# A change to a kernel

A Trainium2 kernel in raw Bass for eight cores. Each change is traced through the code before it is run; then its result is given, and at the end why.

## The inputs

From the reference program:

~~~python
kernel_name = 'mk_vit_tower_postln_d1_tok_img256_r4_b70ae5'
~~~

The reference program's inputs, by name, type and shape, before any split over the cores:

~~~text
x: float32 [128, 64, 64, 3]
L0_tok_fc0_w: float32 [3, 32]
L0_tok_fc0_b: float32 [32]
L0_tok_sw0: float32 [32, 32, 20, 20]
L0_tok_cw0: float32 [32, 32]
L0_tok_cb0: float32 [32]
L0_tok_sw1: float32 [32, 32, 20, 20]
L0_tok_cw1: float32 [32, 32]
L0_tok_cb1: float32 [32]
L0_tok_sw2: float32 [32, 32, 20, 20]
L0_tok_cw2: float32 [32, 32]
L0_tok_cb2: float32 [32]
L0_tok_sw3: float32 [32, 32, 20, 20]
L0_tok_cw3: float32 [32, 32]
L0_tok_cb3: float32 [32]
L0_tok_fc1_w: float32 [32, 64]
L0_tok_fc1_b: float32 [64]
L0_tok_fc2_w: float32 [64, 1]
L0_tok_fc2_b: float32 [1]
L0_attn_Wk: float32 [64, 64]
L0_attn_Wv: float32 [64, 64]
L0_attn_Wr: float32 [64, 64]
L0_attn_Wo: float32 [64, 64]
L0_attn_Wk_ffn: float32 [64, 256]
L0_attn_Wv_ffn: float32 [256, 64]
L0_attn_Wr_ffn: float32 [64, 64]
L0_attn_g1: float32 [64]
L0_attn_b1: float32 [64]
L0_attn_g2: float32 [64]
L0_attn_b2: float32 [64]
L0_attn_spatial_decay: float32 [64]
L0_attn_spatial_first: float32 [64]
L0_ffn_W1: float32 [64, 256]
L0_ffn_b1: float32 [256]
L0_ffn_Wg: float32 [256, 8]
L0_ffn_bg: float32 [8]
L0_ffn_Wd: float32 [8, 256, 64]
L0_ffn_bd: float32 [8, 64]
~~~

## The kernel

This version passes the check below. Parts that the changes do not touch are left out, as marked.

~~~python
from contextlib import ExitStack
import numpy as np
import concourse.bass as bass
from concourse import mybir
F32 = mybir.dt.float32
ALU = mybir.AluOpType
ACT = mybir.ActivationFunctionType
AX = mybir.AxisListType
B, HW, CH, MODES, LAYERS = 128, 64, 32, 20, 4
G = 16
CORES = B // G
PAIRS, QUADS = G // 2, G // 4
J = 4
OCTS = PAIRS // J
OCT = 2 * HW * HW
KR = 2 * MODES
HID, E = 256, 8
T64, CT = HW, HW
TOK, TILES = G * HW // 2, G * HW // 128
TAIL_W = (("ident", 128), ("wk", 128), ("wv", 128), ("wr", 128), ("wo", 128), ("wr_f", 128), ("wk_f", 2 * HID), ("w1", 2 * HID),
          ("wv_f", 2 * CT), ("wg", 2 * E), ("wd", 2 * E * CT), ("b1m", 2), ("bd", TOK), ("bg", TILES * E), ("rank", TILES * E),
          ("g1", 1), ("b1", 1), ("g2", 1), ("b2", 1), ("decay", 1), ("first", 1), ("eps", 1))
TAIL_WORDS = sum(words for name, words in TAIL_W)
NEG = -1e38
FC2_COLS = 15 + 32
FC = 128 + FC2_COLS
W_MODES = list(range(0, MODES, 2)) + list(range(1, MODES, 2))
def dft_tables():
# ... lines 29 to 36 left out
    for i in range(2):
        over_h[i, :, 0, 0], over_h[i, :, 0, 1] = cos, -sin
        over_h[i, :, 1, 0], over_h[i, :, 1, 1] = sin, cos
        rows = back_h[64 * i:64 * i + KR].reshape(4, 2, 5, 2, 2, 4, 8)
        c6, s6 = (a.T.reshape(4, 5, 4, 2, 8).transpose(0, 1, 3, 2, 4) for a in (cos, sin))
        rows[:, 0, :, :, 0], rows[:, 1, :, :, 0] = c6, -s6
        rows[:, 0, :, :, 1], rows[:, 1, :, :, 1] = s6, c6
        back_w[64 * i:64 * i + MODES, i], back_w[64 * i + 32:64 * i + 32 + MODES, i] = (twice * cos.T)[W_MODES], (-twice * sin.T)[W_MODES]
    for i in range(J):
        for odd in range(2):
            over_w[i, :, odd, 0, :, i // 2, i % 2], over_w[i, :, odd, 1, :, i // 2, i % 2] = cos[:32, odd::2], -sin[:32, odd::2]
    return {"t_over_w": over_w.reshape(128, J * KR), "t_over_h": over_h.reshape(128, 2 * KR),
# ... lines 49 to 51 left out
            "t_bias": np.concatenate([np.eye(128), np.tile(np.arange(128) % CH == 24, (128, 1))], axis=1)}
def build(nc, t, out):
    with ExitStack() as ctx:
        def sem(name):
            return ctx.enter_context(nc.semaphore(name))
        MODE_WORDS = CH // 2 * KR * G + 2 * 5 * MODES * CH
        fc0_w = ctx.enter_context(nc.sbuf_tensor("fc0_parts", [128, 256], F32))[:, :]
        WORDS = 53208 - 256 - MODE_WORDS
        arena = ctx.enter_context(nc.sbuf_tensor("arena", [128, WORDS], F32))
        with nc.sbuf_tensor("modes", [128, MODE_WORDS], F32) as modes:
            pass
        parts = ctx.enter_context(nc.sbuf_tensor("parts", [128, MODE_WORDS], F32))
        ps = ctx.enter_context(nc.psum_tensor("ps", [128, 8, 512], F32))
        top = [0]
        def take(n):
            top[0] += n
            assert top[0] <= WORDS, top
            return arena[:, top[0] - n:top[0]]
# ... lines 70 to 75 left out
        TW = 4096
        T = [take(TW), take(TW)]
        XT = take(4096)
        GEL = ([T[i // 4][:, 1024 * (i % 4):1024 * (i % 4) + 1024] for i in range(8)]
# ... lines 80 to 82 left out
        Z = arena[:, top[0] - 8192:top[0]]
        Y = modes[:, 0:CH // 2 * KR * G]
        VW = MODES * CH
        V = [T[0][:, VW * g:VW * g + VW] for g in range(5)] + [Y[:, 8192 + VW * g:8192 + VW * g + VW] for g in range(3)]
        ZS = [Y[:, 0:8192], Z]
        SW = 5 * 8 * CH
        stage = take(SW)
        SF = 5 * MODES * CH
        S = modes[:, MODE_WORDS - 2 * SF:MODE_WORDS - SF]
        W = [take(8 * 128) for a in range(5)] + [T[1][:, a * 1024:(a + 1) * 1024] for a in range(4)] + [T[0][:, 2560:3584]]
        W_ALL = arena[:, top[0] - 5 * 1024:top[0]]
# ... lines 94 to 97 left out
        XQ = MODE_WORDS - SF
# ... lines 99 to 103 left out
        SLOTS = 4
# ... lines 105 to 108 left out
        NCONST = 4
        consts, biases_loaded, quads_loaded, layer_w = (sem(n) for n in ("consts", "biases_loaded", "quads_loaded", "layer_w"))
        gated = sem("gated")
        xin_loaded = [sem(f"xin_loaded{i}") for i in range(SLOTS)]
        fc0_loaded, fc0_summed, fc0_negated, bias_sb, bias_ps, ones_loaded = (
            sem(n) for n in ("fc0_loaded", "fc0_summed", "fc0_negated", "bias_sb", "bias_ps", "ones_loaded"))
        xq_ready, fold0_ps, x0_ps, x0_dve, idle_ready = (sem(n) for n in ("xq_ready", "fold0_ps", "x0_ps", "x0_dve", "idle_ready"))
        x_ready = sem("x_ready")
        halves_sb, halves_dve, t_sb, y_ps, y_sb = (sem(n) for n in ("halves_sb", "halves_dve", "t_sb", "y_ps", "y_sb"))
        f2_ps, xt_sb = sem("f2_ps"), sem("xt_sb")
        staged, w_spread, a_spread = [sem(f"staged{i}") for i in range(3)], sem("w_spread"), sem("a_spread")
        mix_ps, s_sb = sem("mix_ps"), sem("s_sb")
        v_loaded, v_first = [sem(f"v_loaded{i}") for i in range(PAIRS)], sem("v_first")
        z_ps, z_dve, o_ps = sem("z_ps"), sem("z_dve"), sem("o_ps")
        fc_loaded = sem("fc_loaded")
        fc1_ps, g_sb, fc2_ps, ht_sb = (sem(n) for n in ("fc1_ps", "g_sb", "fc2_ps", "ht_sb"))
        tp_ps, c_ps = sem("tp_ps"), sem("c_ps")
        tail_loaded, stored, dve_step, var_in, std_in = (sem(n) for n in ("tail_loaded", "stored", "dve_step", "var_in", "std_in"))
        ln_in, hT_sb, kvr_ps, y_in, wo_ps = sem("ln_in"), sem("hT_sb"), sem("kvr_ps"), sem("y_in"), sem("wo_ps")
        kf_ps, r2_ps, relu_sb, kk_sb, vf_ps = sem("kf_ps"), sem("r2_ps"), sem("relu_sb"), sem("kk_sb"), sem("vf_ps")
        w1_ps, hid_sb, hid_lo_sb, wd_split, lg_ps = (sem(n) for n in ("w1_ps", "hid_sb", "hid_lo_sb", "wd_split", "lg_ps"))
        prod_sb, ex_ps, gates_in, gT_ps, gT_sb = sem("prod_sb"), sem("ex_ps"), sem("gates_in"), sem("gT_ps"), sem("gT_sb")
        bd_ps, bd_sb, v_in, sig_sb, scan_in = sem("bd_ps"), sem("bd_sb"), sem("v_in"), sem("sig_sb"), sem("scan_in")
        top_in, past_in, p_in, exp_sb, logits_in = sem("top_in"), sem("past_in"), sem("p_in"), sem("exp_sb"), sem("logits_in")
        centred, summed, prod_act, new_v_in = sem("centred"), sem("summed"), sem("prod_act"), sem("new_v_in")
        pool_y, x1_in, hx_in, out_ready = sem("pool_y"), sem("x1_in"), sem("hx_in"), sem("out_ready")
        block = ctx.enter_context(nc.Block())
        def bank(i):
            return ps[:, i, :]
        Y_RING, F2_PAIRS, S_RING, Z_PAIRS = (4, 5, 6, 7), (0, 2), (4, 5, 6, 7), (4, 6)
        OUT_PAIRS, LAST_PAIRS = (0, 2) * 6 + (4, 6, 0, 2), (0, 2) * 8
        UNITS = ((0, 0, 0), (0, 1, 0), (0, 2, 0), (0, 0, 1), (0, 3, 0), (0, 1, 1), (1, 0, 0), (0, 2, 1),
                 (1, 1, 0), (0, 3, 1), (1, 2, 0), (1, 0, 1), (1, 3, 0), (1, 1, 1), (1, 2, 1), (1, 3, 1))
        HID_RING, EX_RING, TP_BANKS = (0, 1, 2, 4), (3, 5, 6), ((0, 7), (6, 0), (6, 0))
        WARM_FIRST, WARM_SECOND = 3, 4
        WARM = (4, 0, 11, 3, 1, 4, 1, 1)
        FC_ORDER = tuple(range(0, 12, 2)) + tuple(range(1, 12, 2)) + tuple(range(12, 32))
        FC1_PAIRS, FC2_BANK = (4, 6) * 3 + (0, 2) + (4, 6, 2) * 8, 0
        def fc_block(n):
            return G * (n % 2) + n // 2
        def r(ap):
            return ap.bitcast(mybir.dt.float32r)
        def out_pair(l, n):
            return (LAST_PAIRS if l == LAYERS - 1 else OUT_PAIRS)[n]
        def bank8(i):
            return ps[:, i, :].rearrange("p (h w) -> p h w", h=8)
        def load_x(eng):
            for s in range(SLOTS):
                src = t["x"][s // 2, :, 2048 * (s % 2):2048 * (s % 2) + 2048].rearrange("p (q f) -> q p f", q=4)
                eng.dma_start(xq[:, 512 * s:512 * s + 512], src).then_inc(xin_loaded[s], 16)
        def x0_half(s, i, half):
            h0 = 32 * (s % 2) + 16 * half
            return x[:, s // 2 * OCT:(s // 2 + 1) * OCT].rearrange("p (h i w) -> p i h w", h=HW, i=2)[:, i, h0:h0 + 16, :]
        def x0_psum(g, half):
            b = X0_BANKS[g] + 2 * half
            return ps[:, b:b + 2, :].rearrange("p b (h w) -> p (b h) w", w=HW)
        def xcols(c, i):
            o, k = divmod(c, 8)
            return x[:, o * OCT:(o + 1) * OCT].rearrange("p (h i w) -> p i h w", h=HW, i=2)[:, i, 8 * k:8 * k + 8, :]
        ACT_SPREADS = {7: 4, 12: 6}
        POOL_SPREADS = {n: i + 1 for i, n in enumerate(n for n in range(15) if n not in ACT_SPREADS)}
        def x_rows(l, u, hh):
            last = max(n for n, (o, k, i) in enumerate(UNITS) if (o, i) == divmod(u, 2) and k // 2 == hh)
            return (l - 1) * 32 + 24 + 2 * (last + 1)
        FOLDS = [(u, hh) for u in range(2) for hh in range(2)] + [(u, hh) for hh in range(2) for u in (2, 3)]
        TURNS = (0, 1, 2, 3, 4, 6, 5, 7)
        DVE_FOLDS = (12, 13)
        def half_sums(eng, ops, l, q, done):
            e, odd = l * 16 + q, q % 2
            u, hh = FOLDS[q // 2]
            if q >= 6:
                eng.wait_ge(t_sb, l * 16 + 2 * TURNS.index((q - 6) // 2) + q % 2 + 1)
            else:
                eng.wait_ge(t_sb, l * 16)
            eng.wait_ge(x_ready, x_rows(l, u, hh))
            src = x[:, u // 2 * OCT:(u // 2 + 1) * OCT].rearrange(
                "p (h i v w) -> p i v h w", h=HW, i=2, v=2)[:, u % 2, :, 32 * hh:32 * hh + 32, :]
            ops.tensor_tensor(halves[e % 6].rearrange("p (h w) -> p h w", w=32), src[:, 0], src[:, 1],
                              ALU.subtract if odd else ALU.add).then_inc(done, 1)
        def spread(n, by_act=False):
            tt, a = divmod(n, 5)
            Q = 4 if tt < 2 else 2
# ... lines 191 to 200 left out
        def s_part(s, tt, a):
            return s[:, a * 640:a * 640 + 640].rearrange("p (o y) -> p o y", o=CH)[:, :, 8 * tt:min(8 * tt + 8, MODES)]
        def z_pair(n):
            return Z_PAIRS[n % 2]
        def z_turn(n):
            g, oh = divmod(n, 2)
            j0 = 4 * (g // 2 % 2) + g % 2
            dst = ZS[g // 4].rearrange("p (h j o e) -> p j o h e", h=16, j=8, e=2)
            return dst[:, j0:j0 + 3:2, 16 * oh:16 * oh + 16], ps[:, z_pair(n):z_pair(n) + 2, :]
        def load_v(eng, g, c0=0, c1=VW, loaded=None, sides=(0, 1)):
            for kk in sides:
                p0 = 4 * (g // 2) + 2 * kk + g % 2
                src = S[p0:p0 + 113:16, :].rearrange("p (a f) -> p a f", a=5)[:, :, c0:c1]
                eng.dma_start(V[g][64 * kk:64 * kk + KR, c0:c1], src).then_inc(loaded or v_loaded[g], 16)
        tail_w = W_ALL[:, 0:TAIL_WORDS]
        c0, cut = 0, {}
        for name, words in TAIL_W:
            cut[name] = tail_w[:, c0:c0 + words]
            c0 += words
        bufs = [x[:, TOK * i:TOK * i + TOK] for i in range(2 * G)]
        (dev, hT, decay_t, v_sb, r_sb, top_now, carry_e, new_e, past_e, now_e,
         past_p, now_v, den, x1, hx, r2_sb, vf_sb, moe, res) = bufs[:19]
        new_v = moe
        kk, hid = x[:, 19 * TOK:23 * TOK], x[:, 23 * TOK:27 * TOK]
        o_all, q_all, p_all = (x[:, 27 * TOK + (TOK + 8) * i:27 * TOK + (TOK + 8) * i + TOK + 1] for i in range(3))
        hid_hi, hid_lo, wd_hi, wd_lo = (parts[:, i:i + n] for i, n in ((0, 2048), (2048, 2048), (MODE_WORDS - SF, 1024), (MODE_WORDS - SF + 1024, 1024)))
        PROD, POOL_SUMS = (E + 1) * CT, TILES - 2
        ACT_PRODUCTS = (3, 6)
        prod = [Z[:, PROD * k:PROD * k + PROD] for k in range(TILES)]
        prod_all = Z[:, 0:PROD * TILES]
        stats = [Z[:, PROD * TILES + 64 * i:PROD * TILES + 64 * i + 64] for i in range(9)]
        bn, mv, rstd = stats[0][:, 0:6 * TILES], stats[1][:, 0:2 * TILES], stats[2][:, 0:TILES]
        lg, gate, pmax, psum_e = stats[3], stats[4], stats[5][:, 0:TILES], stats[6][:, 0:TILES]
        spare, exps = stats[7], stats[8]
        gT = Z[:, PROD * TILES + 640:PROD * TILES + 768]
        def starts(ap):
            return ap.rearrange("p (q t) -> p q t", t=T64)[:, :, 0:1]
        def by_row(ap):
            return ap.rearrange("p (m h) -> p h m", h=4)
        def by_tile(ap):
            return ap.rearrange("p (h m) -> p h m", h=4)
        def part(ap, h):
            return ap[:, 128 * h:128 * h + 128]
        def products(n):
            acts = len([m for m in ACT_PRODUCTS if m <= n])
            return (prod_act, acts) if n in ACT_PRODUCTS else (prod_sb, n + 1 - acts)
        def gated_tile(n):
            return 2 * (n % 4) + n // 4
        def tail_tensor(pe):
            mm = nc.tensor.matmul
            def keep_warm(n):
                for _ in range(n):
                    mm(bank(3), cut["ident"], cut["wd"][:, 0:TOK], start=True, stop=True)
            def turn(i, src):
                for h in range(4):
                    pe.wait_ge(ln_in, 2 * i + h // 2 + 1)
                    ins = nc.tensor.transpose(part(bank(TP_BANKS[i][h // 2]), h % 2), part(src, h), cut["ident"])
                    if h % 2:
                        ins.then_inc(tp_ps, 1)
            def hidden(w, filled):
                for i in range(2):
                    for m in range(2):
                        c = HID * i + 128 * m
                        mm(bank(HID_RING[2 * i + m]), cut[w][:, c:c + 128], hT, start=True, stop=True).then_inc(filled, 1)
            pe.wait_ge(tail_loaded, 16)
            keep_warm(WARM[0])
            turn(0, dev)
            keep_warm(WARM[1])
            pe.wait_ge(hT_sb, 2)
            for b, w in ((1, "wk"), (2, "wv"), (4, "wr")):
                mm(bank(b), cut[w], hT, start=True, stop=True).then_inc(kvr_ps, 1)
            keep_warm(WARM[2])
            pe.wait_ge(y_in, 1)
            for h in range(4):
                mm(part(bank(5), h), by_row(past_p)[:, h], cut["wo"], start=True, stop=True).then_inc(wo_ps, 1)
            keep_warm(WARM[3])
            turn(1, dev)
            keep_warm(WARM[4])
            pe.wait_ge(hT_sb, 4)
            hidden("wk_f", kf_ps)
            for h in range(4):
                mm(part(bank(7), h), part(hT, h), cut["wr_f"], start=True, stop=True).then_inc(r2_ps, 1)
            for i in range(2):
                pe.wait_ge(kk_sb, 2 * i + 2)
                for h in range(4):
                    for m in range(2):
                        c = 64 * (2 * h + i)
                        f = TOK * (2 * i + m)
                        ins = mm(bank(5)[:, c:c + 64], part(kk[:, f:f + TOK], h), cut["wv_f"][:, 64 * m:64 * m + 64],
                                 start=m == 0, stop=m == 1)
            ins.then_inc(vf_ps, 1)
            keep_warm(WARM[5])
            turn(2, dev)
            keep_warm(WARM[6])
            pe.wait_ge(hT_sb, 6)
            hidden("w1", w1_ps)
            keep_warm(WARM[7])
            for i in range(2):
                pe.wait_ge(hid_sb, 2 * i + 2)
                for h in range(4):
                    for m in range(2):
                        k, f = 2 * h + i, TOK * (2 * i + m)
                        ins = mm(bank(7)[:, E * k:E * k + E], part(hid[:, f:f + TOK], h), cut["wg"][:, E * m:E * m + E],
                                 start=m == 0, stop=m == 1)
            ins.then_inc(lg_ps, 1)
            pe.wait_ge(wd_split, 4)
            for n in range(TILES):
                i, h = divmod(n, 4)
                pe.wait_ge(hid_lo_sb, 2 * i + 2)
                if n >= 3:
                    pe.wait_ge(*products(n - 3))
                o = bank(EX_RING[n % 3])
                for m in range(2):
                    f, w = TOK * (2 * i + m), slice(TOK * m, TOK * m + TOK)
                    hi, lo = (r(part(a[:, f:f + TOK], h)) for a in (hid_hi, hid_lo))
                    mm(o, hi, r(wd_hi[:, w]), start=m == 0, stop=False)
                    mm(o, hi, r(wd_lo[:, w]), start=False, stop=False)
                    ins = mm(o, lo, r(wd_hi[:, w]), start=False, stop=m == 1)
                ins.then_inc(ex_ps, 1)
                if n == 1:
                    pe.wait_ge(gates_in, 1)
                    nc.tensor.transpose(bank(0)[0:64, 0:128], gate, cut["ident"]).then_inc(gT_ps, 1)
                    mm(bank(1), cut["ident"], dev, start=True, stop=False)
                    pe.wait_ge(gT_sb, 1)
                    mm(bank(1), gT[0:64, :], cut["bd"][0:64, :], start=False, stop=True).then_inc(bd_ps, 1)
        def tail_scalar(act):
            tables = [0]
            def table(f):
                nc.scalar.activation(spare[:, tables[0]:tables[0] + 1], cut["eps"], f)
                tables[0] += 1
            def norm(i):
                act.wait_ge(var_in, i + 1)
                nc.scalar.activation(rstd, mv.rearrange("p (k s) -> p k s", s=2)[:, :, 1], ACT.Sqrt,
                                     bias=cut["eps"]).then_inc(std_in, 1)
            def turned(i, dst, gain=1.0, bias=0.0):
                for k in range(2):
                    act.wait_ge(tp_ps, 2 * i + k + 1)
                    src = bank(TP_BANKS[i][k])[:, 0:256].rearrange("p (h m) -> p h m", h=2)
                    nc.scalar.activation(dst[:, 2 * k:2 * k + 2], src, ACT.Identity, scale=gain, bias=bias).then_inc(hT_sb, 1)
            act.wait_ge(tail_loaded, 16)
            table(ACT.Sqrt)
            norm(0)
            table(ACT.Exp)
            turned(0, by_row(hT), cut["g1"], cut["b1"])
            act.wait_ge(kvr_ps, 2)
            nc.scalar.activation(v_sb, bank(2), ACT.Identity).then_inc(v_in, 1)
            for i, ap in enumerate((carry_e, new_e, now_e)):
                act.wait_ge(scan_in, i + 1)
                nc.scalar.activation(ap, ap, ACT.Exp).then_inc(exp_sb, 1)
            act.wait_ge(past_in, 1)
            nc.scalar.activation(past_e, past_e, ACT.Exp).then_inc(exp_sb, 1)
# ... lines 352 to 355 left out
            table(ACT.Sigmoid)
            turned(1, by_tile(hT), cut["g2"], cut["b2"])
            for f in range(4):
                act.wait_ge(kf_ps, f + 1)
                nc.scalar.activation(kk[:, TOK * f:TOK * f + TOK], bank(HID_RING[f]), ACT.Relu).then_inc(relu_sb, 1)
            act.wait_ge(r2_ps, 4)
            nc.scalar.activation(r2_sb, bank(7), ACT.Sigmoid).then_inc(sig_sb, 1)
# ... lines 363 to 366 left out
            for f in range(4):
                act.wait_ge(w1_ps, f + 1)
                nc.scalar.activation(hid[:, TOK * f:TOK * f + TOK], bank(HID_RING[f]), ACT.Gelu,
                                     bias=cut["b1m"][:, f % 2:f % 2 + 1]).then_inc(hid_sb, 1)
            table(ACT.Exp)
            act.wait_ge(logits_in, 1)
            nc.scalar.activation(exps, lg, ACT.Exp).then_inc(exp_sb, 1)
            table(ACT.Sqrt)
            act.wait_ge(bd_ps, 1)
            nc.scalar.activation(prod_all.rearrange("p (k e c) -> p k e c", k=TILES, c=CT)[:, :, 0],
                                 bank(1).rearrange("p (k c) -> p k c", c=CT), ACT.Identity).then_inc(bd_sb, 1)
            for n in ACT_PRODUCTS:
                k = gated_tile(n)
                act.wait_ge(ex_ps, n + 1)
                act.wait_ge(gates_in, 1)
                for e in range(E):
                    ins = nc.scalar.mul(prod[k][:, CT * (e + 1):CT * (e + 2)], bank(EX_RING[n % 3])[:, CT * e:CT * e + CT],
                                        gate[:, E * k + e:E * k + e + 1])
                ins.then_inc(prod_act, 1)
            norm(3)
        def tail_gpsimd(pool):
            pool.wait_ge(tail_loaded, 16)
            pool.wait_ge(o_ps, LAYERS * 32)
            for m in range(2):
                w = slice(TOK * m, TOK * m + TOK)
                nc.gpsimd.tensor_tensor(r(wd_hi[:, w]), cut["wd"][:, w], zero.to_broadcast([128, TOK]),
                                        ALU.add).then_inc(wd_split, 1)
                pool.wait_ge(wd_split, 2 * m + 1)
                nc.gpsimd.tensor_tensor(r(wd_lo[:, w]), cut["wd"][:, w], wd_hi[:, w], ALU.subtract).then_inc(wd_split, 1)
            pool.wait_ge(v_in, 1)
            pool.wait_ge(exp_sb, 2)
# ... lines 398 to 405 left out
            pool.wait_ge(pool_y, 2)
            nc.gpsimd.tensor_tensor(past_p, past_p, now_v, ALU.add).then_inc(pool_y, 1)
            pool.wait_ge(pool_y, 3)
            pool.wait_ge(sig_sb, 1)
            nc.gpsimd.tensor_tensor(past_p, past_p, r_sb, ALU.mult).then_inc(pool_y, 1)
            pool.wait_ge(x1_in, 1)
            nc.gpsimd.tensor_tensor(hx, ht, x1, ALU.add).then_inc(hx_in, 1)
            for n in range(POOL_SUMS):
                k = gated_tile(n)
                pool.wait_ge(*products(n))
                lower, upper = (prod[k][:, c:c + E // 2 * CT] for c in (CT, CT + E // 2 * CT))
                nc.gpsimd.tensor_tensor(lower, lower, upper, ALU.add).then_inc(summed, 1)
        def tail_vector(dve):
            steps, norms = [0], [0]
            def step(ins):
                steps[0] += 1
                ins.then_inc(dve_step, 1)
                dve.wait_ge(dve_step, steps[0])
            tt, stt = nc.vector.tensor_tensor, nc.vector.scalar_tensor_tensor
            reduce = nc.vector.tensor_reduce
            def tile(ap, k):
                return ap[:, CT * k:CT * k + CT]
            def moments(src, k):
                return nc.vector.bn_stats(bn[:, 6 * k:6 * k + 6], tile(src, k))
            def aggregate(k):
                return nc.vector.bn_aggr(mv[:, 2 * k:2 * k + 2], bn[:, 6 * k:6 * k + 6])
            def tiles(ap):
                return ap.rearrange("p (k c) -> p k c", c=CT)
            def normalise(src, dst, done):
                norms[0] += 1
                dve.wait_ge(var_in, norms[0])
                means = mv.rearrange("p (k s) -> p k s", s=2)[:, :, 0:1]
                tt(tiles(dst), tiles(src), means.to_broadcast([128, TILES, CT]), ALU.subtract).then_inc(centred, 1)
                dve.wait_ge(std_in, norms[0])
                step(nc.vector.reciprocal(rstd, rstd))
                dve.wait_ge(centred, norms[0])
                for i in range(2):
                    half, k = dst[:, TOK // 2 * i:TOK // 2 * (i + 1)], slice(TILES // 2 * i, TILES // 2 * (i + 1))
                    scale = rstd[:, k].rearrange("p (k o) -> p k o", o=1).to_broadcast([128, TILES // 2, CT])
                    tt(tiles(half), tiles(half), scale, ALU.mult).then_inc(done, 1)
            def layer_norm(src, dst, done):
                for k in range(TILES):
                    ins = moments(src, k)
                step(ins)
                for k in range(TILES):
                    ins = aggregate(k)
                ins.then_inc(var_in, 1)
                normalise(src, dst, done)
            layer_norm(ht, dev, ln_in)
            dve.wait_ge(tail_loaded, 16)
            nc.vector.memset(o_all[:, 0:1], NEG)
            nc.vector.memset(q_all[:, 0:1], 0.0)
            nc.vector.memset(p_all[:, 0:1], 0.0)
            nc.vector.tensor_scalar(cut["first"], cut["first"], 1.0 / T64, None, ALU.mult)
            step(nc.vector.tensor_scalar(cut["decay"], cut["decay"], 1.0 / T64, None, ALU.mult))
            step(nc.vector.tensor_copy(decay_t, cut["decay"].to_broadcast([128, TOK])))
            step(nc.vector.memset(starts(decay_t), NEG))
            k_ps = bank(1)
            o_prev, o_now = o_all[:, 0:TOK], o_all[:, 1:TOK + 1]
            dve.wait_ge(kvr_ps, 1)
            step(nc.vector.tensor_tensor_scan(o_now, decay_t, k_ps, NEG, ALU.add, ALU.max))
            step(stt(carry_e, o_prev, cut["decay"], o_now, ALU.add, ALU.subtract))
            nc.vector.memset(starts(carry_e), NEG).then_inc(scan_in, 1)
            tt(new_e, k_ps, o_now, ALU.subtract).then_inc(scan_in, 1)
            dve.wait_ge(scan_in, 2)
            step(nc.vector.memset(starts(o_prev), NEG))
            stt(top_now, k_ps, cut["first"], o_prev, ALU.add, ALU.max).then_inc(top_in, 1)
            dve.wait_ge(top_in, 1)
            stt(now_e, k_ps, cut["first"], top_now, ALU.add, ALU.subtract).then_inc(scan_in, 1)
            dve.wait_ge(exp_sb, 2)
            step(nc.vector.tensor_tensor_scan(q_all[:, 1:TOK + 1], carry_e, new_e, 0.0, ALU.mult, ALU.add))
            nc.vector.memset(starts(q_all[:, 0:TOK]), 0.0)
            dve.wait_ge(new_v_in, 1)
            step(nc.vector.tensor_tensor_scan(p_all[:, 1:TOK + 1], carry_e, new_v, 0.0, ALU.mult, ALU.add))
            nc.vector.memset(starts(p_all[:, 0:TOK]), 0.0).then_inc(p_in, 1)
            dve.wait_ge(exp_sb, 4)
            step(tt(den, past_e, q_all[:, 0:TOK], ALU.mult))
            step(tt(den, den, now_e, ALU.add))
            step(nc.vector.reciprocal(den, den))
            dve.wait_ge(pool_y, 4)
            tt(past_p, past_p, den, ALU.mult).then_inc(y_in, 1)
            dve.wait_ge(wo_ps, 4)
            tt(x1, ht, bank(5), ALU.add).then_inc(x1_in, 1)
            dve.wait_ge(x1_in, 1)
            layer_norm(x1, dev, ln_in)
            for f in range(4):
                dve.wait_ge(relu_sb, f + 1)
                k = kk[:, TOK * f:TOK * f + TOK]
                tt(k, k, k, ALU.mult).then_inc(kk_sb, 1)
            dve.wait_ge(vf_ps, 1)
            dve.wait_ge(sig_sb, 2)
            step(tt(vf_sb, r2_sb, bank(5), ALU.mult))
            dve.wait_ge(hx_in, 1)
            step(tt(x1, hx, vf_sb, ALU.add))
            layer_norm(x1, dev, ln_in)
            for f in range(4):
                c = slice(TOK * f, TOK * f + TOK)
                dve.wait_ge(hid_sb, f + 1)
                step(nc.vector.tensor_copy(r(hid_hi[:, c]), hid[:, c]))
                tt(r(hid_lo[:, c]), hid[:, c], hid_hi[:, c], ALU.subtract).then_inc(hid_lo_sb, 1)
            def te(ap):
                return ap.rearrange("p (k e) -> p k e", e=E)
            def over_e(ap):
                return ap.rearrange("p (k o) -> p k o", o=1).to_broadcast([128, TILES, E])
            dve.wait_ge(lg_ps, 1)
            step(tt(lg, bank(7)[:, 0:E * TILES], cut["bg"], ALU.add))
            step(reduce(pmax, te(lg), AX.X, ALU.max))
            tt(te(lg), te(lg), over_e(pmax), ALU.subtract).then_inc(logits_in, 1)
            dve.wait_ge(logits_in, 1)
            step(stt(gate, lg, 0.0, cut["rank"], ALU.is_equal, ALU.mult))
            step(reduce(pmax, te(gate), AX.X, ALU.max))
            step(tt(te(gate), te(gate), over_e(pmax), ALU.is_equal))
            dve.wait_ge(exp_sb, 5)
            step(reduce(psum_e, te(exps), AX.X, ALU.add))
            step(nc.vector.reciprocal(psum_e, psum_e))
            tt(te(gate), te(gate), over_e(psum_e), ALU.mult).then_inc(gates_in, 1)
            dve.wait_ge(gates_in, 1)
            def product(n):
                k = gated_tile(n)
                dve.wait_ge(ex_ps, n + 1)
                tt(prod[k][:, CT:PROD].rearrange("p (e c) -> p e c", e=E), bank(EX_RING[n % 3]).rearrange("p (e c) -> p e c", e=E),
                   gate[:, E * k:E * k + E].rearrange("p (e o) -> p e o", o=1).to_broadcast([128, E, CT]),
                   ALU.mult).then_inc(prod_sb, 1)
            def expert_sum(n):
                k = gated_tile(n)
                dve.wait_ge(bd_sb, 1)
                if n < POOL_SUMS:
                    dve.wait_ge(summed, n + 1)
                else:
                    dve.wait_ge(*products(n))
                m = 1 + (E // 2 if n < POOL_SUMS else E)
                step(reduce(tile(moe, k), prod[k][:, 0:CT * m].rearrange("p (e c) -> p c e", e=m), AX.X, ALU.add))
                step(moments(moe, k))
                return aggregate(k)
            product(0)
            dve.wait_ge(gT_ps, 1)
            nc.vector.tensor_copy(gT[0:64, :], bank(0)[0:64, 0:128]).then_inc(gT_sb, 1)
            product(1)
            for n in range(2, TILES):
                if n not in ACT_PRODUCTS:
                    product(n)
                expert_sum(n - 2)
            expert_sum(TILES - 2)
            expert_sum(TILES - 1).then_inc(var_in, 1)
            normalise(moe, res, out_ready)
        @block.gpsimd
        def _(pool):
            pool.dma_start(quads, t["t_quads"]).then_inc(quads_loaded, 16)
            nc.gpsimd.memset(zero, 0.0).then_inc(gated, 1)
            pool.wait_ge(gated, 1)
            def fold(l, quarters):
                for q in quarters:
                    half_sums(pool, nc.gpsimd, l, q, halves_sb)
            pool.wait_ge(quads_loaded, 16)
            pool.wait_ge(staged[0], 16)
            for n in range(5):
                spread(n)
            for l in range(LAYERS):
                pool.wait_ge(staged[1], l * 16 + 16)
                pool.wait_ge(y_ps, l * 32 + 32)
                for n in (5, 6, 8, 9):
                    spread(n)
                pool.wait_ge(staged[2], l * 16 + 16)
                for n in (10, 11, 13, 14):
                    pool.wait_ge(mix_ps, l * 15 + n - 9)
                    spread(n)
                if l + 1 < LAYERS:
                    pool.wait_ge(staged[0], l * 16 + 32)
                    for n in range(5):
                        spread(n)
                    pool.wait_ge(v_first, 32 * (l + 1))
                    for g in range(PAIRS):
                        pool.wait_ge(v_loaded[g], 32 * (l + 1))
                    fold(l + 1, [q for q in range(16) if q not in DVE_FOLDS])
            tail_gpsimd(pool)
        @block.sync
        def _(sp):
            load_x(sp)
            for dst, name in ((over_w, "t_over_w"), (over_h, "t_over_h"),
                              (back_h, "t_back_h"), (back_w, "t_back_w")):
                sp.dma_start(dst, t[name]).then_inc(consts, 16)
            sp.dma_start(stage, t["sw"][0, 0:128]).then_inc(staged[0], 16)
            sp.wait_ge(w_spread, 5)
            sp.dma_start(stage, t["sw"][0, 128:256]).then_inc(staged[1], 16)
            for l in range(LAYERS):
                if l:
                    sp.wait_ge(x_ready, l * 32 + 24)
                sp.dma_start(cwb, t["cwb"][l]).then_inc(layer_w, 16)
                sp.wait_ge(w_spread, l * 13 + 9)
                sp.wait_ge(a_spread, l * 6 + 4)
                sp.dma_start(stage[0:64, :], t["sw"][l, 256:320]).then_inc(staged[2], 16)
                sp.wait_ge(s_sb, l * 15 + 15)
                load_v(sp, 0, 0, VW // 2, v_first, sides=(0,))
                load_v(sp, 0, VW // 2, VW, sides=(0,))
                load_v(sp, 1, sides=(0,))
                for g in range(2, PAIRS):
                    load_v(sp, g)
                sp.wait_ge(w_spread, l * 13 + 13)
                if l + 1 < LAYERS:
                    sp.wait_ge(a_spread, l * 6 + 6)
                    sp.dma_start(stage, t["sw"][l + 1, 0:128]).then_inc(staged[0], 16)
                    sp.wait_ge(w_spread, l * 13 + 18)
                    sp.dma_start(stage, t["sw"][l + 1, 128:256]).then_inc(staged[1], 16)
            sp.wait_ge(mix_ps, LAYERS * 15)
            sp.dma_start(tail_w, t["tail_w"]).then_inc(tail_loaded, 16)
            sp.wait_ge(v_first, 32 * LAYERS)
            for g in range(PAIRS):
                sp.wait_ge(v_loaded[g], 32 * LAYERS)
            sp.dma_start(fc_raw, t["fc_w"]).then_inc(fc_loaded, 16)
            for i in range(2):
                sp.dma_start(fc2_w[1][64 * i:64 * i + 64, :], t["fc_w"][64 - 64 * i:128 - 64 * i, 128:FC]).then_inc(fc_loaded, 16)
            for i in range(2):
                c = slice(TOK // 2 * i, TOK // 2 * (i + 1))
                sp.wait_ge(out_ready, i + 1)
                sp.dma_start(out[:, c], res[:, c]).then_inc(stored, 16)
            sp.wait_ge(stored, 32)
        @block.tensor
        def _(pe):
            mm = nc.tensor.matmul
            pe.wait_ge(idle_ready, 1)
            for n in range(WARM_FIRST):
                mm(bank(1), idle[:, 0:128], idle, start=True, stop=True)
            pe.wait_ge(bias_sb, 1)
            for i in range(2):
                m = mm(bank(2)[:, 128 * i:128 * i + 128], bias_t[:, 128:256], bias_rows, start=True, stop=True)
            m.then_inc(bias_ps, 1)
            for n in range(WARM_SECOND):
                mm(bank(1), idle[:, 0:128], idle, start=True, stop=True)
            pe.wait_ge(fc0_negated, 1)
            def fold0(g):
                s, i = FOLD0[g]
                pe.wait_ge(xq_ready, s + 1)
                for odd in range(2):
                    for v in range(2):
                        for q in range(4):
                            rows = slice(32 * q, 32 * q + 32)
                            o = bank(FOLD0_BANKS[g] + q)[:, 256 * odd:256 * odd + 256].rearrange("p (h w) -> p h w", w=32)
                            w = (fc0_n if odd and v else fc0_w)[rows, 128 * i:128 * i + 128]
                            src = xq[rows, 512 * s:512 * s + 512].rearrange("p (h v w) -> p v h w", v=2, w=32)[:, v]
                            m = mm(o, w, src, start=v == 0, stop=v == 1)
                m.then_inc(fold0_ps, 1)
            def x0(g):
                s, i = X0_ORDER[g]
                for q in range(4):
                    rows = slice(32 * q, 32 * q + 32)
                    m = mm(bank(X0_BANKS[g] + q), fc0_w[rows, 128 * i:128 * i + 128], xq[rows, 512 * s:512 * s + 512],
                           start=True, stop=True)
                m.then_inc(x0_ps, 1)
            def fc1(k):
# ... lines 655 to 660 left out
                for j in range(4):
                    for e in (2 * k, 2 * k + 1):
                        rows, a, c0 = slice(32 * j, 32 * j + 32), (j + e) % 2, 512 * fc_block(FC_ORDER[e])
                        ins = mm(bank(FC1_PAIRS[e] + j // 2)[64 * a:64 * a + 64, :], fc1_w[rows, 64 * (j % 2):64 * (j % 2) + 64],
                                 x[rows, c0:c0 + 512], start=True, stop=True)
                ins.then_inc(fc1_ps, 1)
            def fc2(b):
                pe.wait_ge(g_sb, max(FC_ORDER.index(2 * b), FC_ORDER.index(2 * b + 1)) + 1)
                for half in range(2):
                    for v in (2 * b, 2 * b + 1):
                        e, q = FC_ORDER.index(v), 2 * half + v % 2
                        ins = mm(bank(FC2_BANK)[32 * q:32 * q + 32, :], fc2_w[e % 2][:, 15 - b:47 - b],
                                 gel[e][:, 512 * half:512 * half + 512], start=b == 0, stop=b == G - 1)
                ins.then_inc(fc2_ps, 1)
            fold0(0)
            fold0(1)
# ... lines 677 to 679 left out
            for l in range(LAYERS):
                pe.wait_ge(consts, 16 * NCONST)
                for u in range(4):
# ... lines 683 to 690 left out
                    for k in range(8):
# ... lines 692 to 696 left out
                        for c in range(2):
                            o = bank(Y_RING[n % 4])[:, 160 * c:160 * c + 160].rearrange("p (x v m) -> p x v m", x=2, v=2)
                            for odd in range(2):
                                for p in range(0, 128, 64):
                                    c0 = odd * 2048 + (2 * k + c) * 128
                                    m = mm(o[p:p + 64, :, odd], T[u % 2][:, c0 + p // 64:c0 + 128:2], over_w[:, 80 * odd:80 * odd + 80],
                                           start=True, stop=True)
                        m.then_inc(y_ps, 1)
                for n in range(6):
# ... lines 706 to 716 left out
                    for out_ri in range(2):
                        for ri in range(2):
                            for q in range(4 if tt < 2 else 2):
                                for e in range(2):
                                    rows, t0, c0 = slice(64 * e, 64 * e + 64), MODES * (2 * ri + out_ri), (MODES * ri + 8 * tt + 2 * q + k2) * 256
                                    m = mm(bank(F2_PAIRS[n % 2] + e)[32 * q:32 * q + MODES, 256 * out_ri:256 * out_ri + 256],
                                           over_h[rows, t0:t0 + MODES], Y[rows, c0:c0 + 256], start=ri == 0, stop=ri == 1)
                    m.then_inc(f2_ps, 1)
                for n in range(15):
                    tt, a = divmod(n, 5)
                    P = 128 if tt < 2 else 64
# ... lines 728 to 757 left out
                def channels(m):
# ... lines 759 to 762 left out
                    for g in range(2):
                        for n in (2 * m, 2 * m + 1):
                            o, k, i = UNITS[n]
                            for a in range(2):
                                rows, cols = (slice(64 * b, 64 * b + 64) for b in (a, a ^ i))
                                ins = mm(bank8(out_pair(l, n) + g)[cols], cw[rows, rows],
                                         xcols(8 * o + 2 * k + g, i)[rows], start=True, stop=False)
                    ins.then_inc(c_ps, 1)
                def finish(n):
                    o, k, i = UNITS[n]
                    pe.wait_ge(z_dve, l * 16 + 8 * o + 4 * i + 4)
                    pe.wait_ge(c_ps, l * 8 + n // 2 + 1)
                    for h in range(8):
                        for a in range(2):
                            z0 = (4 * k + h // 2) * 512 + (4 * i + 2 * a) * 64 + h % 2
                            for g in range(2):
                                q, cols = slice(64 * g, 64 * g + 64), slice(64 * a, 64 * a + 64)
                                m = mm(bank(out_pair(l, n) + g)[cols, 64 * h:64 * h + 64],
                                       ZS[o][q, z0:z0 + 127:2], back_w[q, q], start=False, stop=h == 7)
                    m.then_inc(o_ps, 2)
# ... lines 783 to 829 left out
            def x0(g, half):
                act.wait_ge(x0_ps, g + 1)
                nc.scalar.activation(x0_half(*X0_ORDER[g], half), x0_psum(g, half), ACT.Identity).then_inc(x_ready, 2)
# ... lines 833 to 860 left out
                def fc_gelu(e):
                    act.wait_ge(fc1_ps, e // 2 + 1)
                    if e >= 18:
                        act.wait_ge(fc2_ps, FC_ORDER[e - 10] // 2 + 1)
                    pair = ps[:, FC1_PAIRS[e]:FC1_PAIRS[e] + 2, :].rearrange("p b f -> p (b f)")
                    nc.scalar.activation(gel[e], pair, ACT.Gelu, bias=fc1_b).then_inc(g_sb, 1)
# ... lines 867 to 881 left out
        def _(dve):
# ... lines 883 to 886 left out
            dve.wait_ge(bias_ps, 1)
            nc.vector.tensor_tensor(fc0_w, fc0_raw, bank(2)[:, 0:256], ALU.add).then_inc(fc0_summed, 1)
            dve.wait_ge(fc0_summed, 1)
            nc.vector.tensor_scalar(fc0_n, fc0_w, -1.0, None, ALU.mult).then_inc(fc0_negated, 1)
            def turn0(g):
                s, i = FOLD0[g]
                dve.wait_ge(fold0_ps, g + 1)
                for odd in range(2):
                    src = ps[:, FOLD0_BANKS[g]:FOLD0_BANKS[g] + 4, 256 * odd:256 * odd + 256]
                    dst = T[i][:, 2048 * odd:2048 * odd + 2048].rearrange(
                        "p (c h e) -> p h c e", h=HW, e=2)[:, 32 * (s % 2):32 * (s % 2) + 32]
                    nc.vector.transpose(dst, src).then_inc(t_sb, 1)
            def turn(l, u, quarter):
                hh, odd = divmod(quarter, 2)
                q = 2 * FOLDS.index((u, hh)) + odd
                e = l * 16 + q
                if q in DVE_FOLDS:
                    dve.wait_ge(halves_dve, (l - 1) * 2 + q - 11)
                else:
                    dve.wait_ge(halves_sb, (l - 1) * 14 + (q if q < 12 else q - 2) + 1)
                src = halves[e % 6].rearrange("p (h w) -> p h w", w=32)
                dst = T[u % 2][:, 2048 * odd:2048 * odd + 2048].rearrange(
                    "p (c h e) -> p h c e", h=HW, e=2)[:, 32 * hh:32 * hh + 32]
                nc.vector.transpose(dst, src).then_inc(t_sb, 1)
# ... lines 911 to 914 left out
            for l in range(LAYERS):
# ... lines 916 to 925 left out
                for n in range(6):
                    M = 128 if n < 4 else 64
# ... lines 928 to 953 left out
            dve.wait_ge(fc2_ps, G)
            nc.vector.tensor_scalar(ht, bank(FC2_BANK), fc2_b, None, ALU.add).then_inc(ht_sb, 1)
            dve.wait_ge(ht_sb, 1)
            tail_vector(dve)
def twice(a):
    n = a.shape[1]
    d = np.zeros((128, 2 * n), a.dtype)
    d[:64, :n], d[64:, n:] = a, a
    return d
def tail_weights(a):
    A, F = "L0_attn_", "L0_ffn_"
    halves = lambda w: w.reshape(2, 128, -1).transpose(1, 0, 2).reshape(128, -1)
    column = lambda v: np.tile(v, 2).reshape(128, 1)
# ... lines 967 to 969 left out
    w = {"ident": np.eye(128, dtype=np.float32), "wk": twice(a[A + "Wk"]), "wv": twice(a[A + "Wv"]), "wr": twice(a[A + "Wr"]),
# ... lines 971 to 973 left out
         "bg": np.tile(a[F + "bg"], (128, TILES)),
         "rank": np.tile(np.arange(E, 0, -1).astype(np.float32), (128, TILES)),
# ... lines 976 to 979 left out
def laid_out(inputs):
# ... lines 981 to 985 left out
    F = a["x"].dtype
    d["fc0_w"] = np.zeros((128, 256), F)
    for q, i, j in np.ndindex(4, 2, J):
        row, col = 32 * q + 12 * i + 3 * j, 128 * i + CH * j
# ... lines 990 to 1002 left out
    d["fc_b"] = np.stack([np.tile(a["L0_tok_fc0_b"], 4), np.tile(a["L0_tok_fc1_b"], 2),
# ... lines 1004 to 1009 left out
def kernel(**inputs):
    import concourse.bacc as bacc
    from concourse.bass_utils import run_bass_kernel_spmd
    nc = bacc.Bacc("TRN2", target_bir_lowering=False, num_devices=1)
    in_maps = laid_out(inputs)
    t = {k: nc.dram_tensor(k, v.shape, F32, kind="ExternalInput").ap() for k, v in in_maps[0].items()}
    out = nc.dram_tensor("out", (128, TOK), F32, kind="ExternalOutput").ap()
    build(nc, t, out)
    r = run_bass_kernel_spmd(nc, in_maps, core_ids=list(range(CORES)))
    h = np.stack([r.results[c]["out"] for c in range(CORES)])
    return h.reshape(CORES, 2, OCTS, 2, 16, 4, 2, CT).transpose(0, 2, 1, 3, 6, 4, 5, 7).reshape(B, HW, CT)
~~~

## The check

Each version is built for the chip and then run in the instruction-level simulator with its race detector on. The run must end, and the outputs must be finite and agree with the reference within bounds. A version can fail by a data race, a semaphore race, a deadlock, NaN or inf, wrong values, a read of memory that it has not written, or a refusal by the build. The simulator fills memory that was never written with NaN and refuses most reads of bytes that still belong to an earlier tile. The race detector takes semaphore waits and drains, with what follows from them, as order. Queue order serves between TensorE's matmuls and transposes, except in the row-tile case below; on another engine it does not order a compute instruction's write after an earlier compute instruction's read, whatever the distance. It also counts as data races, when nothing orders them, two engines on one PSUM bank and 32-partition quadrant, reads included; two matmuls from different row tiles of one tiling mode into one bank and quadrant; and two Pool instructions in which different Q7 cores both read or both write the same 16 partitions, the cores being counted from each operand's start partition. A wait on an engine's compute instruction covers its earlier compute instructions. Most reads of SBUF or PSUM bytes last written under another tensor's name are refused, padding included.

## Change 1, to the kernel above

~~~diff
--- before.py
+++ after.py
@@ -131,6 +131,7 @@
         bd_ps, bd_sb, v_in, sig_sb, scan_in = sem("bd_ps"), sem("bd_sb"), sem("v_in"), sem("sig_sb"), sem("scan_in")
         top_in, past_in, p_in, exp_sb, logits_in = sem("top_in"), sem("past_in"), sem("p_in"), sem("exp_sb"), sem("logits_in")
         centred, summed, prod_act, new_v_in = sem("centred"), sem("summed"), sem("prod_act"), sem("new_v_in")
+        lgT_ps, lgT_sb, moe_in, bn_in = sem("lgT_ps"), sem("lgT_sb"), sem("moe_in"), sem("bn_in")
         pool_y, x1_in, hx_in, out_ready = sem("pool_y"), sem("x1_in"), sem("hx_in"), sem("out_ready")
         block = ctx.enter_context(nc.Block())
         def bank(i):
@@ -141,7 +142,8 @@
                  (1, 1, 0), (0, 3, 1), (1, 2, 0), (1, 0, 1), (1, 3, 0), (1, 1, 1), (1, 2, 1), (1, 3, 1))
         HID_RING, EX_RING, TP_BANKS = (0, 1, 2, 4), (3, 5, 6), ((0, 7), (6, 0), (6, 0))
         WARM_FIRST, WARM_SECOND = 3, 4
-        WARM = (4, 0, 11, 3, 1, 4, 1, 1)
+        WARM = (4, 0, 11, 3, 1, 4, 1)
+        LG_BANKS = (7, 2)
         FC_ORDER = tuple(range(0, 12, 2)) + tuple(range(1, 12, 2)) + tuple(range(12, 32))
         FC1_PAIRS, FC2_BANK = (4, 6) * 3 + (0, 2) + (4, 6, 2) * 8, 0
         def fc_block(n):
@@ -232,7 +234,7 @@
         bn, mv, rstd = stats[0][:, 0:6 * TILES], stats[1][:, 0:2 * TILES], stats[2][:, 0:TILES]
         lg, gate, pmax, psum_e = stats[3], stats[4], stats[5][:, 0:TILES], stats[6][:, 0:TILES]
         spare, exps = stats[7], stats[8]
-        gT = Z[:, PROD * TILES + 640:PROD * TILES + 768]
+        gT, lgT = (Z[:, PROD * TILES + a:PROD * TILES + b] for a, b in ((640, 768), (768, 1024)))
         def starts(ap):
             return ap.rearrange("p (q t) -> p q t", t=T64)[:, :, 0:1]
         def by_row(ap):
@@ -294,14 +296,24 @@
             keep_warm(WARM[6])
             pe.wait_ge(hT_sb, 6)
             hidden("w1", w1_ps)
-            keep_warm(WARM[7])
+            def logits(i):
+                for m in range(2):
+                    f = TOK * (2 * i + m)
+                    for h in range(4):
+                        ins = mm(bank(LG_BANKS[i])[32 * h:32 * h + E, 0:128], cut["wg"][:, E * m:E * m + E],
+                                 part(hid[:, f:f + TOK], h), start=m == 0, stop=m == 1)
+                ins.then_inc(lgT_ps, 1)
+            pe.wait_ge(hid_sb, 2)
+            logits(0)
+            mm(bank(1), cut["ident"], dev, start=True, stop=False)
+            pe.wait_ge(hid_sb, 4)
+            logits(1)
             for i in range(2):
-                pe.wait_ge(hid_sb, 2 * i + 2)
+                pe.wait_ge(lgT_sb, i + 1)
                 for h in range(4):
-                    for m in range(2):
-                        k, f = 2 * h + i, TOK * (2 * i + m)
-                        ins = mm(bank(7)[:, E * k:E * k + E], part(hid[:, f:f + TOK], h), cut["wg"][:, E * m:E * m + E],
-                                 start=m == 0, stop=m == 1)
+                    k, rows = 2 * h + i, slice(32 * h, 32 * h + E)
+                    ins = mm(bank(0)[:, E * k:E * k + E], lgT[rows, 128 * i:128 * i + 128], cut["ident"][rows, rows],
+                             start=True, stop=True)
             ins.then_inc(lg_ps, 1)
             pe.wait_ge(wd_split, 4)
             for n in range(TILES):
@@ -320,7 +332,7 @@
                 if n == 1:
                     pe.wait_ge(gates_in, 1)
                     nc.tensor.transpose(bank(0)[0:64, 0:128], gate, cut["ident"]).then_inc(gT_ps, 1)
-                    mm(bank(1), cut["ident"], dev, start=True, stop=False)
+                if n == 2:
                     pe.wait_ge(gT_sb, 1)
                     mm(bank(1), gT[0:64, :], cut["bd"][0:64, :], start=False, stop=True).then_inc(bd_ps, 1)
         def tail_scalar(act):
@@ -498,17 +510,23 @@
             dve.wait_ge(hx_in, 1)
             step(tt(x1, hx, vf_sb, ALU.add))
             layer_norm(x1, dev, ln_in)
+            def logits_out(i):
+                c = slice(128 * i, 128 * i + 128)
+                dve.wait_ge(lgT_ps, i + 1)
+                nc.vector.tensor_copy(lgT[:, c], bank(LG_BANKS[i])[:, 0:128]).then_inc(lgT_sb, 1)
             for f in range(4):
                 c = slice(TOK * f, TOK * f + TOK)
                 dve.wait_ge(hid_sb, f + 1)
                 step(nc.vector.tensor_copy(r(hid_hi[:, c]), hid[:, c]))
                 tt(r(hid_lo[:, c]), hid[:, c], hid_hi[:, c], ALU.subtract).then_inc(hid_lo_sb, 1)
+                if f in (1, 2):
+                    logits_out(f - 1)
             def te(ap):
                 return ap.rearrange("p (k e) -> p k e", e=E)
             def over_e(ap):
                 return ap.rearrange("p (k o) -> p k o", o=1).to_broadcast([128, TILES, E])
             dve.wait_ge(lg_ps, 1)
-            step(tt(lg, bank(7)[:, 0:E * TILES], cut["bg"], ALU.add))
+            step(tt(lg, bank(0)[:, 0:E * TILES], cut["bg"], ALU.add))
             step(reduce(pmax, te(lg), AX.X, ALU.max))
             tt(te(lg), te(lg), over_e(pmax), ALU.subtract).then_inc(logits_in, 1)
             dve.wait_ge(logits_in, 1)
@@ -534,9 +552,13 @@
                 else:
                     dve.wait_ge(*products(n))
                 m = 1 + (E // 2 if n < POOL_SUMS else E)
-                step(reduce(tile(moe, k), prod[k][:, 0:CT * m].rearrange("p (e c) -> p c e", e=m), AX.X, ALU.add))
-                step(moments(moe, k))
-                return aggregate(k)
+                reduce(tile(moe, k), prod[k][:, 0:CT * m].rearrange("p (e c) -> p c e", e=m), AX.X, ALU.add).then_inc(moe_in, 1)
+            def expert_moments(n):
+                dve.wait_ge(moe_in, n + 1)
+                moments(moe, gated_tile(n)).then_inc(bn_in, 1)
+            def expert_aggregate(n):
+                dve.wait_ge(bn_in, n + 1)
+                return aggregate(gated_tile(n))
             product(0)
             dve.wait_ge(gT_ps, 1)
             nc.vector.tensor_copy(gT[0:64, :], bank(0)[0:64, 0:128]).then_inc(gT_sb, 1)
@@ -545,8 +567,17 @@
                 if n not in ACT_PRODUCTS:
                     product(n)
                 expert_sum(n - 2)
-            expert_sum(TILES - 2)
-            expert_sum(TILES - 1).then_inc(var_in, 1)
+                if n > 2:
+                    expert_moments(n - 3)
+                if n > 3:
+                    expert_aggregate(n - 4)
+            for n in range(TILES, TILES + 2):
+                expert_sum(n - 2)
+                expert_moments(n - 3)
+                expert_aggregate(n - 4)
+            expert_moments(TILES - 1)
+            expert_aggregate(TILES - 2)
+            expert_aggregate(TILES - 1).then_inc(var_in, 1)
             normalise(moe, res, out_ready)
         @block.gpsimd
         def _(pool):
~~~

### Trace

1. Hunks in order.
 - New semaphores `lgT_ps, lgT_sb, moe_in, bn_in`.
 - `WARM` loses its last entry, and `LG_BANKS = (7, 2)` appears.
 - `lgT` is added in Z at words PROD*TILES+768 to +1024.
 - tail_tensor: the logits become transposed products into banks 7 and 2 at rows 32h to 32h+8. `mm(bank(1), ident, dev)` moves earlier. Eight small matmuls go from `lgT` into bank 0. The wait on gT_sb moves from n==1 to n==2.
 - tail_vector: `logits_out` copies banks 7 and 2 to `lgT`, and the logits are read from bank 0.
 - `expert_sum` is split into reduce, `expert_moments` and `expert_aggregate`, with a staggered loop.

2. Space and names. PROD = 9*64 = 576 and TILES = 8, so PROD*TILES = 4608 and lgT ends at 4608+1024 = 5632, inside the 8192 words of Z. stats ends at 4608+576 = 5184 and gT covers 5248 to 5376, so lgT from 5376 is disjoint. Z and lgT belong to the arena tensor, so no foreign name is involved. `WARM[7]` is no longer indexed and the entries 0 to 6 remain.

3. Transposed logits, i = 0. PE waits `hid_sb, 2`, then for m = 0,1 and h = 0..3 writes `bank(7)[32 * h:32 * h + E, 0:128]` with K = 128, M = 8, N = 128. The stationary operand is `wg` [128, 8] and the moving one is hid part h. Does start=True for one h clear another's bits? The Trainium skill's PSUM page gives the zero region as the bank times the quadrants written. Each h owns one quadrant, so the four groups are independent. All use K = 128 from partition 0, hence no row tiles differ here.

4. Bank reuse. Bank 7 was last read by ACT in `nc.scalar.activation(r2_sb, bank(7), ACT.Sigmoid)`, issued before the Gelu that raises hid_sb, and a wait on a later ACT instruction covers it. Bank 2 is HID_RING[2], read by Gelu f=2. logits(1) waits `hid_sb, 4`, which covers it. Bank 1 is HID_RING[1], read by Gelu f=1, covered by `hid_sb, 2`. Bank 0 is HID_RING[0], covered as well. `dev` was complete at ln_in 6, which PE awaited in turn(2), and no printed line rewrites it afterwards.

5. DVE copy. `nc.vector.tensor_copy(lgT[:, c], bank(LG_BANKS[i])[:, 0:128])` reads all 128 partitions although the new matmuls write 8 per quadrant. Are rows 8 to 31 unwritten? Bank 7 was filled by the `wr_f` matmuls for h = 0..3 (128 partitions, 512 columns), and bank 2 by `hidden("w1", w1_ps)`. Both hold finite data under the same tensor `ps`. The copy waits `lgT_ps, i + 1`, and PE's next writes go to other banks, so no bank is shared with PE during the copy.

6. Waits around lgT. DVE: f=1 needs hid_sb 2, then lgT_ps 1, which PE gives after hid_sb 2. f=2 needs lgT_ps 2, which PE gives after hid_sb 4. ACT's Gelu f=3 needs only w1_ps 4. No circular wait exists. PE then waits lgT_sb 1 and 2.

7. The turn back. For i=0:
 h=0: rows 0:8, k=0, out bank(0)[:, 0:8].
 h=1: rows 32:40, k=2, out bank(0)[:, 16:24].
 h=2: rows 64:72, k=4, out bank(0)[:, 32:40].
 h=3: rows 96:104, k=6, out bank(0)[:, 48:56].
 The operands are `lgT[rows, 128 * i:128 * i + 128]` and `cut["ident"][rows, rows]`: K = 8, M = 128, N = 8. Both start on the same partition, so the values come out as the wanted transposes. Since nothing accumulates, repeated start=True loses no data.

8. Question: in which row tile does each of these run? K = 8 from partition 32h fits one 32-row strip, and the tile row follows from where lhsT and rhs start. The Trainium skill's TensorE page says the row comes from the start partitions of those operands at 0/32/64/96. So h = 0,1,2,3 run in row tiles 0, 32, 64 and 96, all with the same shape 32 by 128, meaning one tiling mode.

9. Destination of the four: always bank 0, all 128 partitions, so each writes all four quadrants of bank 0. The columns are disjoint, yet the rule goes by bank and quadrant. The Trainium skill's PSUM page states that different row tiles cannot access one bank at the same time, and that two such writes collide or give wrong sums. Between h=0 and h=1 there is no wait: only `pe.wait_ge(lgT_sb, i + 1)` at the head of each i, and a single `ins.then_inc(lg_ps, 1)` after everything. PE's queue order does not serve across row tiles of one tiling mode in one bank and quadrant. For i=1 the wait on lgT_sb 2 concerns a DVE copy and orders none of PE's own writes of i=0.

10. Do other places in the kernel do this unharmed? fold0 sends strip q to bank `FOLD0_BANKS[g] + q`; F2 sends e to `F2_PAIRS[n % 2] + e`; finish sends g to bank `+ g`; fc1 with rows 32j uses bank j//2 and half a = (j+e)%2, so two strips in one bank land in different halves within one e. The printed multi-strip code of these blocks separates strips by bank or quadrant, and the new loop does not. The first pair, h=0 against h=1, already collides.

11. Remaining places. Bank 0 afterwards: DVE reads after lg_ps, and the transpose of gate waits gates_in, which comes later. bd matmul at n==2: DVE copies gT before product(1), raising gT_sb, so PE moves on; ACT's product 3 follows bd_sb, and PE n=3 waits only for products(0). No cycle appears.

12. Expert chain. Loop n=2: sum 0. n=3: sum 1, moments 0. n=4: sum 2, moments 1, aggregate 0. n=7: sum 5, moments 4, aggregate 3. n=8: sum 6, moments 5, aggregate 4. n=9: sum 7, moments 6, aggregate 5. Then moments 7, aggregates 6 and 7. moe_in reaches 8 and bn_in 8, and each wait n+1 matches the n-th producer on DVE. The removed steps leave write-then-read pairs covered by moe_in and bn_in. Overwriting bn and mv follows var_in 3 and std_in 3. The final aggregate raises var_in 4 and covers its predecessors.

13. Weighing: the chain of moments, the banks' reuse and the waits close. The one fault is in the eight matmuls from `lgT` into bank 0: different row tiles of one tiling mode write the same bank and quadrants with no semaphore between them. It is present on every schedule and is expected to be reported as a data race before the output is compared.

Verdict before the run: it fails with a data race (chance of passing: 5 in 100).

### Result

The version failed with a data race.

~~~text
PsumBankConflict: PSUM bank conflict (core 0): PE WRITE(ps) and the earlier PE WRITE(ps) both use PSUM bank 0, partitions 0-31, and nothing orders them: the earlier instruction is PE instruction #5026 and engine PE is only synchronized with PE instructions through #5016. PSUM collision: two Tensor Engine matmuls from different row tiles (stationary operands at SBUF partitions 0 and 32, tiling mode 32x128) write the same PSUM bank quadrant (partitions 0-127 and 0-127) without ordering. The PE array runs different row tiles of one tiling mode concurrently; on trn2 this is NRT error 1004 (PSUM_COLLISION) at 4 or more fp32 columns per matmul and silently wrong sums at 1-2 columns.
Prior Instruction I-6176 :  PE Matmult wait:S[lgT_sb]>=1 out=[dt.float32@ps_set:[[4096, 128], [1, 8]]] in=[dt.float32@arena_set+30580:[[36312, 8], [1, 8]], dt.float32@arena_set+26484:[[36312, 8], [1, 128]]] start_tensor_calc=True stop_tensor_calc=True tile_size=(32, 128) tile_position=(0, 0) 
Current Instruction I-6177 :  PE Matmult out=[dt.float32@ps_set+16:[[4096, 128], [1, 8]]] in=[dt.float32@arena_set+1192596:[[36312, 8], [1, 8]], dt.float32@arena_set+1188468:[[36312, 8], [1, 128]]] start_tensor_calc=True stop_tensor_calc=True tile_size=(32, 128) tile_position=(32, 0) 
~~~

## Trying a fix

Step 9 found it: PE #5026 (I-6176, h=0, tile_position (0, 0)) and I-6177 (h=1, (32, 0)) are its unordered pair on bank 0. A repair must put every strip in one row tile; one K=128 matmul per `i`, selecting columns of `ident`, does so.

~~~diff
--- before.py
+++ after.py
@@ -311,8 +311,7 @@
             for i in range(2):
                 pe.wait_ge(lgT_sb, i + 1)
-                for h in range(4):
-                    k, rows = 2 * h + i, slice(32 * h, 32 * h + E)
-                    ins = mm(bank(0)[:, E * k:E * k + E], lgT[rows, 128 * i:128 * i + 128], cut["ident"][rows, rows],
-                             start=True, stop=True)
+                back = bank(0)[:, 0:E * TILES].rearrange("p (h i e) -> p h i e", h=4, i=2)[:, :, i]
+                pick = cut["ident"].rearrange("p (h e) -> p h e", h=4)[:, :, 0:E]
+                ins = mm(back, lgT[:, 128 * i:128 * i + 128], pick, start=True, stop=True)
             ins.then_inc(lg_ps, 1)
             pe.wait_ge(wd_split, 4)
~~~

Both matmuls now use all 128 rows, so no second row tile exists. Columns 8(2h+i)+e match the old layout. New is that `lgT` rows 8 to 31 of each strip enter with weight zero; they hold finite leftovers of banks 7 and 2, copied by `logits_out`. The second start clears bits, not data. The `lg_ps` count stays 1. What remains is the strided operand shapes and a fault hidden later in the moments chain, where the waits appear to close. Chance of passing: 89 in 100.

The patched version passed the check.

The run confirms that one K=128 matmul per `i` leaves no second row tile in bank 0 and that the outputs agree; the patched version was not run on a chip. It cures the fault without an added wait, keeps the transposed logits and gives up the K=8 strip products, so finite leftovers now matter. "A repair must put every strip in one row tile" is too strong: separate banks or waits between the strips would also serve.

## Why change 1 failed

The rule is the one that step 9 cites and the message repeats: TensorE writes from different row tiles of one tiling mode may not be in one bank and quadrant together, even in disjoint columns. Before the change the logits matmuls also shared one bank, but their operands came from all 128 partitions, so there was one row tile. A chip is harmed as well: the message gives error 1004 at 4 or more fp32 columns, and here there are 8 (this kernel: not run on a chip).

The trace in hindsight. The forecast before the first run was right. Steps 7 to 9 decided it and hold: four row tiles, one bank, and no wait between h = 0 and h = 1. Step 10's contrast with `fold0`, F2, `finish` and fc1 recounts correctly, fc1 by halves of a bank.

The patched version keeps the transposed logits, the early `dev` matmul and the staggered sums of step 12, so its pass settles those doubts for the checker. Step 5's copy of all 128 partitions has gained weight: the rows outside each strip's first 8 now enter a matmul, multiplied by zeros of `ident`, which is harmless because they are finite.

No step named a second fault, and none showed. Step 4's "last read" of bank 7 cannot be checked in full from the print, since lines 363 to 366 of the ACT code are left out.

To carry over. When a change makes matmuls read operands from 32-partition strips, derive each one's row tile from its start partition, and require a separate PSUM bank or quadrant, or a real wait or an explicit drain, between different row tiles of one tiling mode, even for disjoint columns. Where the rest of the rows are finite and were last written under the operand's own tensor name, one full-height matmul against zeros avoids the second row tile.
